# A change to a kernel

A Trainium2 kernel in raw Bass. Each change is traced through the code before it is run; then its result is given, and at the end why.

## The inputs

From the reference program:

~~~python
kernel_name = 'mk_perceiver_d1_seqx_r2_09b28c'
~~~

The reference program's inputs, by name, type and shape:

~~~text
x: float32 [8, 128, 512]
ctx_1024: float32 [8, 2048, 512]
L0_xattn_Wq: float32 [512, 512]
L0_xattn_Wk: float32 [512, 512]
L0_xattn_Wv: float32 [512, 512]
L0_xattn_Wo: float32 [512, 512]
L0_xattn_bo: float32 [512]
L0_attn_wq: float32 [512, 1024]
L0_attn_wk_down: float32 [512, 64]
L0_attn_wv_down: float32 [512, 64]
L0_attn_wk_up: float32 [32, 128]
L0_attn_wv_up: float32 [32, 128]
L0_attn_wo: float32 [1024, 512]
L0_ffn_Wg: float32 [512, 8]
L0_ffn_Wu: float32 [8, 512, 1024]
L0_ffn_Wd: float32 [8, 1024, 512]
L0_ffn_W1: float32 [512, 1024]
L0_ffn_W2: float32 [1024, 512]
~~~

## The kernel

This version passes the check below. Parts that the changes do not touch are left out, as marked.

~~~python
from contextlib import ExitStack
import concourse.bass as bass
from concourse import mybir
F32 = mybir.dt.float32
F32R = mybir.dt.float32r
U32 = mybir.dt.uint32
ALU = mybir.AluOpType
ACT = mybir.ActivationFunctionType
AX_X = mybir.AxisListType.X
P = 128
EPS = 1e-5
B, T, D = 8, 128, 512
M = 2048
XH, XD = 8, 64
SH, SKV, SD, LAT = 8, 2, 128, 32
REP = SH // SKV
E, F = 8, 1024
MAX_TILES = B * T // P + (2 * B * T - E) // P + E
ROWS = MAX_TILES + 2
DC = D // P
PAIRS = XH // 2
QT = 512
NQ = M // QT
MT = M // P
# ... lines 25 to 27 left out
CH = 8
# ... lines 29 to 37 left out
def cross_attention(nc, x_ap, ctx_ap, wq_ap, wk_ap, wv_ap, wxo_ap, q_dram, o_dram, rows_dram, wxo, wxo_in, stage, on,
                    o_early):
    with ExitStack() as ctx:
        def sb(name, shape, dt):
# ... lines 42 to 48 stand in the diff
        ctx_h = sb("ctx_h", [P, 2, DC, QT], F32R)
# ... lines 50 to 62 stand in the diff
        mcol = sb("mcol", [P, XH], F32)
        stats = sb("stats", [P, B, 6], F32)
        mv = sb("mv", [P, B, 2], F32)
        rstd = sb("rstd", [P, B], F32)
        wq = s[:, 0:DC, 4:8, :].rearrange("p c a n -> p c (a n)")
# ... lines 68 to 85 stand in the diff
        x_in = [sem("x_in0"), sem("x_in1")]
        wq_in = sem("wq_in")
        wk_in = [sem("wk_in0"), sem("wk_in1")]
# ... lines 89 to 92 left out
        wk_split = sem("wk_split")
        ident_ok = sem("ident_ok")
        ones_ok = sem("ones_ok")
        zero_ok = sem("zero_ok")
# ... lines 97 to 104 left out
        q_lo = sem("q_lo")
        q_stored = sem("q_stored")
        q_in = sem("q_in")
        raw_in = [sem("raw_in0"), sem("raw_in1")]
        hi_done = sem("hi_done")
        split_done = sem("split_done")
        proj_done = sem("proj_done")
        k_hi = sem("k_hi")
# ... lines 113 to 122 stand in the diff
        diag_done = sem("diag_done")
        m_spread = sem("m_spread")
        shifted = sem("shifted")
# ... lines 126 to 132 stand in the diff
        on_done = sem("on_done")
        o_stored = sem("o_stored")
        HB = B // 2
        HT = HB * T
        ZB = 4
        LB = NQ * DC // 2
        NTH = {}
        for b in range(B):
            for kind, g in ("V0", "V1", "K0", "K1", "K2", "V2", "K3", "V3") if b == 0 else \
                    ("K0", "V0", "K1", "V1", "K2", "V2", "K3", "V3"):
                for i in range(4):
                    NTH[b, kind, int(g), i] = len(NTH)
        MADE = {n: key for key, n in NTH.items()}
        def projected(b, kind, g, i):
            return NTH[b, kind, g, i] + 1
        def group_spent(b, g):
            return 1 + max(NTH[b, "K", g, 3], NTH[b, "V", g, 3])
        def nth_k(b, g, p):
# ... lines 151 to 158 stand in the diff
            def load_ctx(b, k):
                sp.dma_start(stage[:, k % 2], ctx_ap[bass.ds(b, 1), k // 2, :, 2 * (k % 2):2 * (k % 2) + 2, :]
                             .rearrange("o p c m -> (o p) c m")).then_inc(raw_in[k % 2], 16)
            def next_ctx(b, k):
                sp.wait_ge(split_done, b * LB + (k - 1))
                load_ctx(b, k)
            def load_weight(raw, ap, i, count):
                sp.dma_start(raw[:, 2 * i:2 * i + 2, :], ap[2 * i * P:(2 * i + 2) * P, :].rearrange("(c p) n -> p c n", p=P)) \
                    .then_inc(count[i], 16)
            def store_queries(half):
                sp.wait_ge(q_lo, (half + 1) * PAIRS)
                for w in range(2):
                    sp.dma_start(q_dram[w, :, :, half * HT:(half + 1) * HT].rearrange("h p t -> p h t"),
# ... lines 172 to 183 stand in the diff
            for i in range(2):
                load_weight(wv_raw, wv_ap, i, wv_in)
                load_ctx(0, i)
# ... lines 187 to 190 left out
            sp.dma_start(wq, wq_ap.rearrange("(c p) n -> p c n", p=P)).then_inc(wq_in, 16)
            for i in range(2):
                load_weight(wk_raw, wk_ap, i, wk_in)
# ... lines 194 to 202 stand in the diff
            sp.wait_ge(q_stored, 16 * 4)
            sp.wait_ge(zero_ok, 1)
            for b in range(1, B):
                for k in range(4):
                    next_ctx(b, k)
                sp.wait_ge(s_done, nth_s(b, 0, 0))
                load_queries(b)
                for k in range(4, LB):
                    next_ctx(b, k)
                store_out(b - 1)
                for n in range(B * T // P + (b - 1) * ZB, min(B * T // P + b * ZB, ROWS)):
                    sp.dma_start(rows_dram[n], wxo[:, 0, :]).then_inc(zeroed, 16)
            sp.wait_ge(zeroed, 16 * (ROWS - B * T // P))
            sp.wait_ge(l_done, LASTB)
            sp.dma_start(wxo[:, :, :], wxo_ap.rearrange("(c p) n -> p c n", p=P)).then_inc(wxo_in, 16)
            sp.wait_ge(split_done, B * LB)
            sp.wait_ge(o_stored, 16 * LASTB)
            sp.dma_start(stage[:, :, :, :].rearrange("p a c n -> p (a c) n"),
                         o_dram[0:HB].rearrange("s p h t -> p s (h t)")).then_inc(o_early, 16)
            sp.wait_ge(wxo_in, 16)
        @block.gpsimd
        def _(pool):
            pool.sem_inc(split_done, 2)
# ... lines 226 to 251 stand in the diff
                nc.gpsimd.tensor_tensor(rstd[:, seqs], rstd[:, seqs], mhalf[:, :].broadcast_to([P, HB]), ALU.pow) \
                    .then_inc(rstd_done, 1)
            steps = [0]
            def link(ins):
                steps[0] += 1
                ins.then_inc(tree_step, 1)
                pool.wait_ge(tree_step, steps[0])
            def tree(b, h):
                room = tree_room(b)
                parts = [s[:, h, 4 * i:4 * i + 4, :].rearrange("p c t -> p (c t)") for i in range(4)]
                pool.wait_ge(exp_done, 2 * (b * XH + h + 1))
                if b + h:
                    pool.wait_ge(sum_done, b * XH + h)
                if h == 0 and b:
                    pool.wait_ge(l_done, b)
                link(nc.gpsimd.tensor_tensor(room, parts[0], parts[1], ALU.add))
                link(nc.gpsimd.tensor_tensor(room, room, parts[2], ALU.add))
                link(nc.gpsimd.tensor_tensor(room, room, parts[3], ALU.add))
                link(nc.gpsimd.tensor_tensor(room[:, 0:2 * T], room[:, 0:2 * T], room[:, 2 * T:4 * T], ALU.add))
                nc.gpsimd.tensor_tensor(sum_room(b, h), room[:, 0:T], room[:, T:2 * T], ALU.add).then_inc(sum_done, 1)
            split_ctx(0, 2)
# ... lines 273 to 280 stand in the diff
                    split_ctx(b, k)
                if b < LASTB:
                    for k in range(4):
                        split_ctx(b + 1, k)
                for h in range(XH if b < LASTB else XH // 2):
                    tree(b, h)
        @block.tensor
        def _(pe):
            def three(out, w_hi, w_lo, m_hi, m_lo, arrive=None):
                for c in range(DC):
                    if arrive:
                        arrive(c)
                    for k, (w, m) in enumerate(((w_hi, m_hi), (w_hi, m_lo), (w_lo, m_hi))):
                        mm = nc.tensor.matmul(out, w(c), m(c), start=(c + k == 0), stop=(c == DC - 1 and k == 2))
                return mm
            def await_bank(n):
# ... lines 297 to 303 stand in the diff
                if c % 2 == 0:
                    pe.wait_ge(wv_split, c // 2 + 1)
                    pe.wait_ge(first_split, c // 2 + 1)
            def arrive_ctx(b, g):
                def arrive(c):
                    if c % 2 == 0:
                        pe.wait_ge(split_done, b * LB + 2 * g + (c // 2 + 1))
                return arrive
            def project_k(b, g, p):
                n = NTH[b, "K", g, p]
                await_bank(n)
                if b == g == p == 0:
                    pe.wait_ge(wk_split, 2)
                h, l = ctx_h[:, g % 2], ctx_l[:, g % 2]
                cols = slice(p * P, (p + 1) * P)
                three(ps_p[:, n % 2, :], lambda c: wk[:, 0, c, cols], lambda c: wk[:, 1, c, cols],
                      lambda c: h[:, c, :], lambda c: l[:, c, :],
                      arrive_ctx(b, g) if p == 0 else None).then_inc(proj_done, 1)
            def project_v(b, g, t):
                n = NTH[b, "V", g, t]
                await_bank(n)
                h, l = ctx_h[:, g % 2], ctx_l[:, g % 2]
                rows = slice(t * P, (t + 1) * P)
# ... lines 327 to 349 stand in the diff
                nc.tensor.matmul(max_room(p), ones_r[:, :], diag[:, p % 2].rearrange("p e t -> p (e t)"),
                                 start=True, stop=True).then_inc(m_spread, 1)
            def values(b, p):
                if p == 0:
                    pe.wait_ge(v_copied, nth_v(b, NQ - 1, 3) + 1)
                    pe.wait_ge(on_done, b)
                for half in range(2):
                    pe.wait_ge(exp_done, 2 * (b * XH + 2 * p + 1) + half + 1)
                    for t in range(8 * half, 8 * half + 8):
                        for e in range(2):
                            h = 2 * p + e
                            mm = nc.tensor.matmul(ps_o[e * XD:(e + 1) * XD, p, :],
# ... lines 362 to 375 stand in the diff
                if i >= 2:
                    pe.wait_ge(xT_copied, n - 1)
                elif half:
                    pe.wait_ge(q_lo, 3 + i)
                for c in range(DC):
                    mm = nc.tensor.transpose(spare[i % 2][:, c * P:(c + 1) * P], x_all[:, n, c * P:(c + 1) * P], ident[:, :])
                mm.then_inc(xT_done, 1)
            def queries(n):
# ... lines 384 to 387 left out
                if p >= 2:
                    pe.wait_ge(q_lo, n - 1)
                for c in range(DC):
                    mm = nc.tensor.matmul(spare[p % 2], wq[:, c, p * P:(p + 1) * P], xnT[:, c, :],
                                          start=(c == 0), stop=(c == DC - 1))
                mm.then_inc(qp_done, 1)
# ... lines 394 to 407 stand in the diff
            def last_group(b):
                def largest(t):
                    if t == 1:
                        turn_max(b, 0)
                    if t == 2:
                        spread_max(b, 0)
# ... lines 414 to 420 stand in the diff
            for t in range(4):
                project_v(0, 1, t)
# ... lines 423 to 436 left out
            values_and_scores(0, 2)
            last_group(0)
            for b in range(1, B):
# ... lines 440 to 459 stand in the diff
                last_group(b)
            for p in range(1, PAIRS):
                turn_max(LASTB, p)
            for p in range(1, PAIRS):
# ... lines 464 to 470 stand in the diff
                act.wait_ge(arrived, 16)
                nc.scalar.activation(hi, raw, ACT.Copy).then_inc(first_hi, 1)
            def query_hi(n):
                half, p = n // PAIRS, n % PAIRS
                act.wait_ge(qp_done, n + 1)
                if n == PAIRS:
                    act.wait_ge(q_stored, 16 * 2)
# ... lines 478 to 509 stand in the diff
                    part = s[:, h, 8 * j:8 * j + 8, :]
                    nc.scalar.activation(part, part, ACT.Exp, scale=X_SCALE).then_inc(exp_done, 1)
# ... lines 512 to 539 stand in the diff
                    query_hi(t - 2)
            for p in range(PAIRS):
# ... lines 542 to 568 stand in the diff
        def _(dve):
            for i in range(2):
                part = slice(2 * i, 2 * i + 2)
                dve.wait_ge(first_hi, 2 * i + 1)
                nc.vector.tensor_tensor(wv[:, 1, part, :], wv_raw[:, part, :], wv[:, 0, part, :], ALU.subtract) \
                    .then_inc(wv_split, 1)
                dve.wait_ge(first_hi, 2 * i + 2)
                nc.vector.tensor_tensor(ctx_l[:, 0, part, :], stage[:, i], ctx_h[:, 0, part, :], ALU.subtract) \
                    .then_inc(first_split, 1)
            def statistics(half):
# ... lines 579 to 583 left out
                for i, n in enumerate(seqs):
# ... lines 585 to 587 left out
                nc.vector.tensor_scalar(rstd[:, half * HB:(half + 1) * HB], mv[:, half * HB:(half + 1) * HB, 1], EPS,
                                        None, ALU.add).then_inc(bn_done, 1)
            def normalise(half):
                dve.wait_ge(rstd_done, half + 1)
                for n in range(half * HB, (half + 1) * HB):
                    nc.vector.tensor_scalar(x_all[:, n, :], x_all[:, n, :], mv[:, n, 0:1], rstd[:, n:n + 1],
                                            ALU.subtract, ALU.mult).then_inc(xn_done, 1)
            def copy_xT(n):
# ... lines 596 to 599 left out
                nc.vector.tensor_copy(xnT[:, :, i * T:(i + 1) * T], spare[i % 2].rearrange("p (c t) -> p c t", c=DC)) \
                    .then_inc(xT_copied, 1)
            def query_low(n):
                p = n % PAIRS
                dve.wait_ge(q_hi, n + 1)
# ... lines 605 to 645 stand in the diff
                                        ALU.max).then_inc(mcol_done, 1)
# ... lines 647 to 655 stand in the diff
                nc.vector.tensor_tensor(s[:, h], s[:, h], largest_score, ALU.subtract).then_inc(shifted, 1)
            def output(b):
# ... lines 658 to 660 left out
                nc.vector.reciprocal(on[:, :, :].rearrange("p h t -> p (h t)"), ps_m[:, :]).then_inc(r_done, 1)
                dve.wait_ge(r_done, b + 1)
                dve.wait_ge(pv_done, (b + 1) * PAIRS)
# ... lines 664 to 672 stand in the diff
            normalise(0)
            for n in range(HB):
                copy_xT(n)
            statistics(1)
# ... lines 677 to 679 left out
            for p in range(PAIRS):
                key_low(0, 0, p)
                if p < 2:
                    query_low(p + 2)
                else:
                    copy_xT(2 * p)
# ... lines 686 to 706 stand in the diff
                key_low(b, 0, 0)
                diagonal(b - 1, 1)
                diagonal(b - 1, 2)
                key_low(b, 0, 1)
# ... lines 711 to 739 stand in the diff
            diagonal(LASTB, 2)
            shift(LASTB, 1)
# ... lines 742 to 751 stand in the diff
    with ExitStack() as ctx:
        def sb(name, shape, dt=F32):
            return ctx.enter_context(nc.sbuf_tensor(name, shape, dt))
        def sem(name):
            return ctx.enter_context(nc.semaphore(name))
        HB = B // 2
# ... lines 758 to 772 left out
        ident = sb("ident2", [P, P])
# ... lines 774 to 787 left out
        sums = sb("sums2", [P, 2, SKV, REP])
# ... lines 789 to 799 left out
        def raw_part(i, flat=True):
            part = wxo[:, 2 * (i % 2):2 * (i % 2) + 2, :]
# ... lines 802 to 853 left out
        def bank(name):
# ... lines 855 to 869 left out
        def copy(ins, name):
            ins.then_inc(copied[PLACE[name][0]], 1)
# ... lines 872 to 889 left out
        exp_done = sem("exp_done2")
# ... lines 891 to 896 left out
        def _(sp):
            sp.dma_start(bo[:, :], bo_ap.rearrange("(a n) -> a n", a=1).broadcast_to([P, D])).then_inc(bo_in, 16)
# ... lines 899 to 906 left out
            for i in range(CH):
# ... lines 908 to 911 left out
                sp.dma_start(raw_part(i, False), weight_source(up_ap[0], down_ap[0], i)) \
                    .then_inc(raw_in[i], 16)
            for i in range(CH):
                sp.wait_ge(raw_in[i], 16)
        @block.gpsimd
        def _(pool):
            pool.memset(mhalf[:, :], -0.5).then_inc(consts, 1)
            pool.memset(ident[:, :], 0.0).then_inc(consts, 1)
            pool.memset(mask[:, :], 0.0).then_inc(consts, 1)
            pool.memset(one[:, :], 1.0).then_inc(one_set, 1)
# ... lines 922 to 927 left out
            for s in range(B):
                pool.wait_ge(x_got[s // HB], 16)
                nc.gpsimd.tensor_tensor(x2[:, s, :], x2[:, s, :], bo[:, :], ALU.add).then_inc(xb_done, 1)
# ... lines 931 to 936 left out
            def split(i):
                pool.wait_ge(raw_in[i], 16)
                nc.gpsimd.tensor_tensor(weight_chunk(hu, hd, i), raw_part(i),
                                        one[:, 0:1].broadcast_to([P, F]), ALU.mult).then_inc(hi_done, 1)
                pool.wait_ge(hi_done, i + 1)
                nc.gpsimd.tensor_tensor(weight_chunk(lu, ld, i), raw_part(i), weight_chunk(hu, hd, i),
                                        ALU.subtract).then_inc(lo_done, 1)
# ... lines 944 to 951 left out
        def _(pe):
# ... lines 953 to 960 left out
            def cross_out(s):
# ... lines 962 to 964 left out
                rows = o_first[:, s] if s < HB else o_mid[:, s - HB] if s < B - 1 else on[:, :, :]
# ... lines 966 to 1022 left out
            def scores(s):
                half = s // HB
                for g in range(SKV):
                    name = f"sc{s}{g}"
                    await_copied(pe, f"kl{half}{g}")
                    await_copied(pe, f"ql{half}{g}")
                    await_empty(pe, name)
                    nc.tensor.matmul(bank(name), ident_r[:, :], mask_r[:, :, :].rearrange("p r t -> p (r t)"),
                                     start=True, stop=False)
                    fill(nc.tensor.matmul(bank(name), qlT[:, g, s * T:(s + 1) * T], kl[:, s % HB, g, :],
                                          start=False, stop=True), name)
# ... lines 1034 to 1056 left out
            def up_high(t, n):
# ... lines 1058 to 1060 left out
                pe.wait_ge(hi_done, DC)
# ... lines 1062 to 1079 left out
            def down_high(t):
                await_empty(pe, f"dn{t}")
                pe.wait_ge(hi_done, CH)
# ... lines 1083 to 1162 left out
        def _(act):
# ... lines 1164 to 1173 left out
            def spread_keys(half, g):
                name = f"kl{half}{g}"
                await_filled(act, name)
                for r in range(REP):
                    rows = slice(r * LAT, (r + 1) * LAT)
                    ins = nc.scalar.activation(kl[rows, :, g, r * T:(r + 1) * T],
                                               bank(name)[rows, :].rearrange("p (s t) -> p s t", s=HB), ACT.Copy)
                copy(ins, name)
            def exps(s):
                par = s % 2
                for g in range(SKV):
                    act.wait_ge(nmx_done, s * SKV + (g + 1))
                    for r in range(REP):
                        ins = nc.scalar.activation(sm[:, par, g, r, :], bank(f"sc{s}{g}")[:, r * T:(r + 1) * T],
# ... lines 1188 to 1196 left out
            nc.scalar.activation(ident_r[:, :], ident[:, :], ACT.Copy).then_inc(rounded, 1)
# ... lines 1198 to 1203 left out
            for c in range(DC):
                nc.scalar.activation(wkd4[:, c].rearrange("p g (r l) -> p g r l", r=REP),
                                     wkd[:, c, :].rearrange("p (g l) -> p g l", g=SKV).unsqueeze(2)
                                     .broadcast_to([P, SKV, REP, LAT]), ACT.Copy).then_inc(wkd4_done, 1)
# ... lines 1208 to 1252 left out
        def _(dve):
# ... lines 1254 to 1268 left out
            def add(name, s):
# ... lines 1270 to 1332 left out
def experts(nc, room, stage, on, up_ap, down_ap, out_ap, rows_dram, meta_dram, x2, xn3, logits, hu0, hd0, lu0, ld0,
            rowT_h, rowT_l, gT_h, gT_l, raw_in, hi_done, lo_done):
    with ExitStack() as ctx:
        def sb(name, shape, dt=F32):
            return ctx.enter_context(nc.sbuf_tensor(name, shape, dt))
        def sem(name):
            return ctx.enter_context(nc.semaphore(name))
        FC = F // P
        NT = B * T // P
# ... lines 1342 to 1348 left out
        ident, before, ones = on[:, 0, :], on[:, 1, :], on[:, 2, :]
# ... lines 1350 to 1362 left out
        top = sb("top", [P, NT, 8])
# ... lines 1364 to 1407 left out
        def raw_part(i, flat=True):
            if i < DC:
                return raw_u[:, i, :]
            part = stage[:, i - DC] if i < DC + 2 else raw_e[:, 2 * (i - DC - 2):2 * (i - DC - 1), :]
            return part.rearrange("p f n -> p (f n)") if flat else part
        def bounds(eng, e):
            lo = eng.value_load(first_i[0:1, bass.ds(e, 1)], min_val=NT, max_val=MAX_TILES)
            hi = eng.value_load(first_i[0:1, bass.ds(e + 1, 1)], min_val=NT + 1, max_val=MAX_TILES)
# ... lines 1416 to 1440 left out
        def _(pool):
# ... lines 1442 to 1487 left out
            for e in range(E):
                lo, hi = bounds(pool, e)
# ... lines 1490 to 1627 left out
        def _(dve):
# ... lines 1629 to 1676 left out
            for k in range(2):
                link(nc.vector.tensor_copy(tags[:, k, :, 0].bitcast(U32), token[:, :]))
                ins = nc.vector.tensor_copy(tags[:, k, :, 1], weight[:, :, k])
# ... lines 1680 to 1724 left out
def perceiver_block(nc, x, ctx_t, xq, xk, xv, xo, xbo, sq, skd, svd, sku, svu, so, gate, up, down, out):
    q_dram = nc.dram_tensor("q_scratch", (2, PAIRS, P, B * T), F32, kind="Internal").ap()
# ... lines 1727 to 1729 left out
    with ExitStack() as ctx:
        wxo = ctx.enter_context(nc.sbuf_tensor("wxo", [P, PAIRS, D], F32))
        wxo_in = ctx.enter_context(nc.semaphore("wxo_in"))
        stage = ctx.enter_context(nc.sbuf_tensor("stage", [P, 2, 2, QT], F32))
        on = ctx.enter_context(nc.sbuf_tensor("on", [P, PAIRS, P], F32))
# ... lines 1735 to 1747 left out
        one = ctx.enter_context(nc.sbuf_tensor("one2", [P, 1], F32))
        raw_in = [ctx.enter_context(nc.semaphore(f"raw_in_w{i}")) for i in range(CH)]
        hi_done = ctx.enter_context(nc.semaphore("hi_done_w"))
# ... lines 1751 to 1781 left out
~~~

## The check

Each version is built for the chip and then run in the instruction-level simulator with its race detector on. The run must end, and the outputs must be finite and agree with the reference within bounds. A version can fail by a data race, a semaphore race, a deadlock, NaN or inf, wrong values, a read of memory that it has not written, or a refusal by the build. The simulator fills memory that was never written with NaN and refuses most reads of bytes that still belong to an earlier tile. The race detector takes semaphore waits and drains, with what follows from them, as order. Queue order serves between TensorE's matmuls and transposes, except in the row-tile case below; on another engine it does not order a compute instruction's write after an earlier compute instruction's read, whatever the distance. It also counts as data races, when nothing orders them, two engines on one PSUM bank and 32-partition quadrant, reads included; two matmuls from different row tiles of one tiling mode into one bank and quadrant; and two Pool instructions in which different Q7 cores both read or both write the same 16 partitions, the cores being counted from each operand's start partition. A wait on an engine's compute instruction covers its earlier compute instructions. Most reads of SBUF or PSUM bytes last written under another tensor's name are refused, padding included.

## Change 1, to the kernel above

~~~diff
--- before.py
+++ after.py
@@ -42,7 +42,7 @@
             return ctx.enter_context(nc.sbuf_tensor(name, shape, dt))
         def sem(name):
             return ctx.enter_context(nc.semaphore(name))
-        RING = MT + 4
+        RING = MT + 3
         LASTB = B - 1
         wk = sb("wk", [P, 2, DC, D], F32R)
         wv = sb("wv", [P, 2, DC, D], F32R)
@@ -50,13 +50,11 @@
         ctx_l = sb("ctx_l", [P, 2, DC, QT], F32R)
         kT = sb("kT", [P, 2, PAIRS, QT], F32R)
         vt = sb("vt", [P, RING, D], F32)
-        q2 = sb("q2", [P, XH, 2, T], F32R)
+        q2 = sb("q2", [P, PAIRS, 2, 2, T], F32R)
         s = sb("s", [P, XH, MT, T], F32)
-        pm = sb("pm", [P, XH, T], F32)
-        pmx = sb("pmx", [P, 2, T], F32)
+        top = sb("s_top", [P, PAIRS, 2, 2, T], F32)
         diag = sb("diag", [P, 2, 2, P], F32R)
         ident = sb("ident", [P, P], F32)
-        ones = sb("ones", [P, XD], F32)
         ones_r = sb("ones_r", [P, P], F32R)
         one = sb("one", [P, 1], F32)
         mhalf = sb("mhalf", [P, 1], F32)
@@ -68,18 +66,20 @@
         xnT = s[:, DC:2 * DC, 4:8, :].rearrange("p c a n -> p c (a n)")
         q_parts = s[:, :, 8:12, :].rearrange("p (w h) a n -> p w h (a n)", w=2)
         x_all = s[:, :, 12:16, :].rearrange("p n a t -> p n (a t)")
-        wv_raw = vt[:, MT - DC:MT, :]
-        wk_raw = vt[:, MT:MT + DC, :]
+        wv_raw = vt[:, RING - 2 * DC:RING - DC, :]
+        wk_raw = vt[:, RING - DC:RING, :]
+        ones = ones_r[:, 0:XD].bitcast(F32)
+        SPENT = B * MT % RING
         def tree_room(b):
-            return wxo[:, 1, :] if b < LASTB else vt[:, 8, :]
+            return wxo[:, 1, :] if b < LASTB else vt[:, SPENT, :]
         def sum_room(b, h):
-            room = wxo[:, 2:4, :] if b < LASTB else vt[:, 9:11, :]
+            room = wxo[:, 2:4, :] if b < LASTB else vt[:, SPENT + 1:SPENT + 3, :]
             return room.rearrange("p a n -> p (a n)")[:, h * T:(h + 1) * T]
         ps_p = ctx.enter_context(nc.psum_tensor("ps_p", [P, 2, 512], F32))
         ps_s = ctx.enter_context(nc.psum_tensor("ps_s", [P, 4, 512], F32))
         ps_m = ctx.enter_context(nc.psum_tensor("ps_m", [P, 512], F32))
         ps_o = ctx.enter_context(nc.psum_tensor("ps_o", [P, PAIRS, P], F32))
-        ps_ab = ps_s[:, :, :].rearrange("p (u k) (i w t) -> p u (k i) w t", u=2, i=2, w=2)
+        ps_e = ps_s[:, :, :].rearrange("p k (i e t) -> p k i e t", i=2, e=2)
         spare = [ps_m[:, :], ps_o[:, :, :].rearrange("p h t -> p (h t)")]
         def max_room(p):
             return ps_s[:, p, 0:2 * T] if p else ps_m[:, 0:2 * T]
@@ -113,10 +113,8 @@
         k_lo = sem("k_lo")
         v_copied = sem("v_copied")
         s_done = sem("s_done")
-        a_copied = sem("a_copied")
-        s_summed = sem("s_summed")
-        part_max = sem("part_max")
-        old_max = sem("old_max")
+        s_copied = sem("s_copied")
+        max_done = sem("max_done")
         pm_done = sem("pm_done")
         t_done = sem("t_done")
         mcol_done = sem("mcol_done")
@@ -126,7 +124,8 @@
         exp_done = sem("exp_done")
         tree_step = sem("tree_step")
         sum_done = sem("sum_done")
-        late_sum = sem("late_sum")
+        q_zero = sem("q_zero")
+        wk_hi = sem("wk_hi")
         pv_done = sem("pv_done")
         l_done = sem("l_done")
         r_done = sem("r_done")
@@ -151,8 +150,8 @@
             return (b * NQ + g) * PAIRS + p
         def nth_v(b, g, t):
             return (b * NQ + g) * 4 + t
-        def nth_s(b, g, h):
-            return (b * NQ + g) * XH + h
+        def nth_s(b, g, p):
+            return (b * NQ + g) * PAIRS + p
         block = ctx.enter_context(nc.Block())
         @block.sync
         def _(sp):
@@ -172,12 +171,11 @@
                                  q_parts[:, w]).then_inc(q_stored, 16)
             def load_queries(b):
                 for w in range(2):
-                    d = q2[:, :, w, :].bitcast(F32).rearrange("p (h e) t -> p h e t", e=2)
                     for e in range(2):
-                        for to in range(2):
-                            sp.dma_start(d[to * XD:(to + 1) * XD, :, e, :],
-                                         q_dram[w, :, e * XD:(e + 1) * XD, bass.ds(b * T, T)]
-                                         .rearrange("h p t -> p h t")).then_inc(q_in, 16)
+                        rows = slice(e * XD, (e + 1) * XD)
+                        sp.dma_start(q2[rows, :, w, e, :].bitcast(F32),
+                                     q_dram[w, :, rows, bass.ds(b * T, T)].rearrange("h p t -> p h t") if b else
+                                     q_parts[rows, w, :, 0:T]).then_inc(q_in, 16)
             def store_out(b):
                 sp.wait_ge(on_done, b + 1)
                 sp.dma_start(o_dram[b], on[:, :, :]).then_inc(o_stored, 16)
@@ -194,9 +192,10 @@
             sp.dma_start(x_all[:, HB:B], x_ap[HB:B].rearrange("b t d -> t b d")).then_inc(x_in[1], 16)
             for k in range(4, 6):
                 next_ctx(0, k)
+            sp.wait_ge(q_lo, PAIRS)
+            sp.wait_ge(q_zero, 4)
+            load_queries(0)
             store_queries(0)
-            sp.wait_ge(q_stored, 16 * 2)
-            load_queries(0)
             for k in range(6, 8):
                 next_ctx(0, k)
             store_queries(1)
@@ -226,26 +225,22 @@
             pool.memset(one[:, :], 1.0).then_inc(ident_ok, 1)
             pool.memset(wxo[:, 0, :], 0.0).then_inc(zero_ok, 1)
             pool.memset(mhalf[:, :], -0.5).then_inc(ident_ok, 1)
-            pool.memset(ones[:, :], 1.0).then_inc(ident_ok, 1)
             pool.memset(ident[:, :], 0.0).then_inc(ident_ok, 1)
-            pool.wait_ge(ident_ok, 4)
+            pool.wait_ge(ident_ok, 3)
             pool.affine_select(out=ident[:, :], in_=ident[:, :], compare_op=ALU.not_equal, fill=1.0, base=0,
                                pattern=[[-1, P]], channel_multiplier=1).then_inc(ident_ok, 1)
             nc.gpsimd.tensor_tensor(ones_r[:, :], one[:, 0:1].broadcast_to([P, P]), one[:, 0:1].broadcast_to([P, P]),
                                     ALU.mult).then_inc(ones_ok, 1)
-            splits = [0]
-            def split(hi, lo, raw, done):
-                nc.gpsimd.tensor_tensor(hi, raw, one[:, 0:1].unsqueeze(2).broadcast_to([P, 2, QT]),
-                                        ALU.mult).then_inc(hi_done, 1)
-                splits[0] += 1
-                pool.wait_ge(hi_done, splits[0])
+            pool.wait_ge(zero_ok, 1)
+            for p in range(PAIRS):
+                nc.gpsimd.tensor_tensor(q2[:, p].rearrange("p w e t -> p (w e t)"), wxo[:, 0, :],
+                                        one[:, 0:1].broadcast_to([P, 4 * T]), ALU.mult).then_inc(q_zero, 1)
+            def rest(lo, raw, hi, done):
                 nc.gpsimd.tensor_tensor(lo, raw, hi, ALU.subtract).then_inc(done, 1)
             def split_ctx(b, k):
                 g, c = k // 2, 2 * (k % 2)
-                if c == 0 and (b or g >= 2):
-                    pool.wait_ge(proj_done, group_spent(b, g - 2) if g >= 2 else group_spent(b - 1, g + 2))
-                pool.wait_ge(raw_in[k % 2], 16 * (b * (LB // 2) + k // 2 + 1))
-                split(ctx_h[:, g % 2, c:c + 2, :], ctx_l[:, g % 2, c:c + 2, :], stage[:, k % 2], split_done)
+                pool.wait_ge(hi_done, b * LB + k - 1)
+                rest(ctx_l[:, g % 2, c:c + 2, :], stage[:, k % 2], ctx_h[:, g % 2, c:c + 2, :], split_done)
             def root(half):
                 pool.wait_ge(bn_done, (2 * HB + 1) * (half + 1))
                 seqs = slice(half * HB, (half + 1) * HB)
@@ -273,8 +268,9 @@
             root(0)
             split_ctx(0, 3)
             for i in range(2):
-                pool.wait_ge(wk_in[i], 16)
-                split(wk[:, 0, 2 * i:2 * i + 2, :], wk[:, 1, 2 * i:2 * i + 2, :], wk_raw[:, 2 * i:2 * i + 2, :], wk_split)
+                part = slice(2 * i, 2 * i + 2)
+                pool.wait_ge(wk_hi, i + 1)
+                rest(wk[:, 1, part, :], wk_raw[:, part, :], wk[:, 0, part, :], wk_split)
             root(1)
             for b in range(B):
                 for k in range(4, LB):
@@ -297,7 +293,7 @@
                 if n >= 2:
                     b, kind, g, i = MADE[n - 2]
                     if kind == "K":
-                        pe.wait_ge(k_lo, 2 * (nth_k(b, g, i) + 1))
+                        pe.wait_ge(k_lo, nth_k(b, g, i) + 1)
                     else:
                         pe.wait_ge(v_copied, nth_v(b, g, i) + 1)
             def arrive_first(c):
@@ -327,23 +323,24 @@
                 three(ps_p[:, n % 2, :], lambda c: h[:, c, rows], lambda c: l[:, c, rows],
                       lambda c: wv[:, 0, c, :], lambda c: wv[:, 1, c, :],
                       None if t or b else arrive_first if g == 0 else arrive_ctx(b, g)).then_inc(proj_done, 1)
-            def scores(b, g, h):
-                n = nth_s(b, g, h)
-                pe.wait_ge(k_lo, 2 * (nth_k(b, g, h // 2) + 1))
-                pe.wait_ge(q_in, (b + 1) * (16 * 8))
+            def scores(b, g, p):
+                n = nth_s(b, g, p)
+                pe.wait_ge(k_lo, nth_k(b, g, p) + 1)
+                pe.wait_ge(q_in, (b + 1) * (16 * 4))
                 if n >= 2:
-                    pe.wait_ge(s_summed, n - 1)
+                    pe.wait_ge(max_done, 2 * (n - 1))
                 for i in range(4):
-                    mm = nc.tensor.matmul(ps_ab[:, n % 2, i].rearrange("p w t -> p (w t)"),
-                                          kT[:, h % 2, h // 2, i * P:(i + 1) * P],
-                                          q2[:, h].rearrange("p w t -> p (w t)"), start=True, stop=True)
+                    out = ps_e[:, 2 * (n % 2) + i // 2, i % 2].rearrange("p e t -> p (e t)")
+                    for c, (w, m) in enumerate(((0, 0), (0, 1), (1, 0))):
+                        mm = nc.tensor.matmul(out, kT[:, w, p, i * P:(i + 1) * P],
+                                              q2[:, p, m].rearrange("p e t -> p (e t)"), start=(c == 0), stop=(c == 2))
                 mm.then_inc(s_done, 1)
             def turn_max(b, p):
-                pe.wait_ge(pm_done, b * XH + 2 * (p + 1))
+                pe.wait_ge(pm_done, b * PAIRS + p + 1)
                 if p:
-                    pe.wait_ge(s_summed, nth_s(b, NQ - 1, XH - 1) + 1)
+                    pe.wait_ge(max_done, 2 * (nth_s(b, NQ - 1, PAIRS - 1) + 1))
                 for e in range(2):
-                    mm = nc.tensor.transpose(max_room(p)[:, e * T:(e + 1) * T], pm[:, 2 * p + e, :], ident[:, :])
+                    mm = nc.tensor.transpose(max_room(p)[:, e * T:(e + 1) * T], top[:, p, 0, e, :], ident[:, :])
                 mm.then_inc(t_done, 1)
             def spread_max(b, p):
                 pe.wait_ge(diag_done, b * PAIRS + p + 1)
@@ -362,14 +359,17 @@
                                                   vt[:, (b * MT + t) % RING, h * XD:(h + 1) * XD], s[:, h, t, :],
                                                   start=(t == 0), stop=(t == MT - 1))
                 mm.then_inc(pv_done, 1)
-            def sums(b):
-                pe.wait_ge(sum_done, (b + 1) * XH if b < LASTB else b * XH + XH // 2)
-                if b == LASTB:
-                    pe.wait_ge(late_sum, XH // 2)
-                for h in range(XH):
-                    mm = nc.tensor.matmul(ps_m[h % 2 * XD:(h % 2 + 1) * XD, h // 2 * T:(h // 2 + 1) * T], ones[:, :],
-                                          sum_room(b, h), start=True, stop=True)
+            def sum_place(h):
+                return ps_m[h % 2 * XD:(h % 2 + 1) * XD, h // 2 * T:(h // 2 + 1) * T]
+            def sums(b, heads):
+                pe.wait_ge(sum_done, b * XH + len(heads))
+                for h in heads:
+                    mm = nc.tensor.matmul(sum_place(h), ones, sum_room(b, h), start=True, stop=True)
                 mm.then_inc(l_done, 1)
+            def sums_of_chunks(p):
+                for t in range(MT):
+                    for h in (2 * p, 2 * p + 1):
+                        nc.tensor.matmul(sum_place(h), ones, s[:, h, t, :], start=(t == 0), stop=(t == MT - 1))
             def turn_x(n):
                 half, i = n // HB, n % HB
                 pe.wait_ge(xn_done, n + 1)
@@ -394,14 +394,12 @@
             def keys_and_scores(b, g, also=None):
                 for p in range(PAIRS):
                     project_k(b, g, p)
-                    scores(b, g - 1, 2 * p)
-                    scores(b, g - 1, 2 * p + 1)
+                    scores(b, g - 1, p)
                     if also:
                         also(p)
             def values_and_scores(b, g, also=None):
                 for t in range(4):
-                    scores(b, g, 2 * t)
-                    scores(b, g, 2 * t + 1)
+                    scores(b, g, t)
                     project_v(b, g, t)
                     if also:
                         also(t)
@@ -414,7 +412,7 @@
                 for p in range(PAIRS):
                     project_k(b, NQ - 1, p)
                 values_and_scores(b, NQ - 1, largest)
-            pe.wait_ge(ident_ok, 5)
+            pe.wait_ge(ident_ok, 4)
             pe.wait_ge(ones_ok, 1)
             for t in range(4):
                 project_v(0, 0, t)
@@ -440,20 +438,16 @@
                 for p in range(PAIRS):
                     project_k(b, 0, p)
                     if p == 0:
-                        turn_max(b - 1, 1)
-                        turn_max(b - 1, 2)
-                    if p == 1:
-                        turn_max(b - 1, 3)
-                        spread_max(b - 1, 1)
-                    if p == 2:
-                        spread_max(b - 1, 2)
-                        spread_max(b - 1, 3)
+                        for i in range(1, PAIRS):
+                            turn_max(b - 1, i)
+                    else:
+                        spread_max(b - 1, p)
                 for t in range(4):
                     project_v(b, 0, t)
                 for p in range(PAIRS):
                     values(b - 1, p)
                 keys_and_scores(b, 1)
-                values_and_scores(b, 1, lambda t: sums(b - 1) if t == 1 else None)
+                values_and_scores(b, 1, lambda t: sums(b - 1, range(XH)) if t == 1 else None)
                 for p in range(PAIRS):
                     project_k(b, 2, p)
                 values_and_scores(b, 2)
@@ -464,7 +458,9 @@
                 spread_max(LASTB, p)
             for p in range(PAIRS):
                 values(LASTB, p)
-            sums(LASTB)
+                if p >= PAIRS // 2:
+                    sums_of_chunks(p)
+            sums(LASTB, range(XH // 2))
         @block.scalar
         def _(act):
             def first_part(hi, raw, arrived):
@@ -478,32 +474,33 @@
                 nc.scalar.activation(q_parts[:, 0, p, :].bitcast(F32R), spare[p % 2], ACT.Copy).then_inc(q_hi, 1)
             def key_hi(b, g, p):
                 act.wait_ge(proj_done, projected(b, "K", g, p))
-                n = nth_s(b, g, 2 * p) - XH
+                n = nth_s(b, g, p) - PAIRS
                 if n >= 0:
-                    act.wait_ge(s_done, n + 2)
-                bank = ps_p[:, NTH[b, "K", g, p] % 2]
-                nc.scalar.activation(kT[0:XD, 0, p, :], bank[0:XD], ACT.Copy).then_inc(k_hi, 1)
-                nc.scalar.activation(kT[XD:P, 1, p, :], bank[XD:P], ACT.Copy).then_inc(k_hi, 1)
+                    act.wait_ge(s_done, n + 1)
+                nc.scalar.activation(kT[:, 0, p, :], ps_p[:, NTH[b, "K", g, p] % 2], ACT.Copy).then_inc(k_hi, 1)
             def copy_v(b, g, t):
                 act.wait_ge(proj_done, projected(b, "V", g, t))
                 if b:
-                    act.wait_ge(pv_done, PAIRS * (b if g else b - 1))
+                    act.wait_ge(pv_done, PAIRS * (b if g or t == 3 else b - 1))
                 nc.scalar.activation(vt[:, nth_v(b, g, t) % RING, :], ps_p[:, NTH[b, "V", g, t] % 2], ACT.Copy) \
                     .then_inc(v_copied, 1)
-            def copy_score(b, g, h):
-                n = nth_s(b, g, h)
+            def copy_score(b, g, p):
+                n = nth_s(b, g, p)
                 act.wait_ge(s_done, n + 1)
                 if b and g == 0:
-                    act.wait_ge(pv_done, (b - 1) * PAIRS + h // 2 + 1)
-                    act.wait_ge(sum_done, (b - 1) * XH + h + 1)
-                if b == h == 0:
+                    act.wait_ge(pv_done, (b - 1) * PAIRS + p + 1)
+                    act.wait_ge(sum_done, (b - 1) * XH + 2 * (p + 1))
+                if b == p == 0:
                     if g == 1:
                         act.wait_ge(qp_done, 2 * PAIRS)
                     if g == 2:
                         act.wait_ge(q_stored, 16 * 4)
                     if g == 3:
                         act.wait_ge(xT_done, B)
-                nc.scalar.activation(s[:, h, 4 * g:4 * g + 4, :], ps_ab[:, n % 2, :, 0, :], ACT.Copy).then_inc(a_copied, 1)
+                for k in range(2):
+                    c = 4 * g + 2 * k
+                    nc.scalar.activation(s[:, 2 * p:2 * p + 2, c:c + 2, :].rearrange("p e i t -> p i e t"),
+                                         ps_e[:, 2 * (n % 2) + k], ACT.Copy).then_inc(s_copied, 1)
             def exps(b, h):
                 act.wait_ge(shifted, b * XH + h + 1)
                 for j in range(2):
@@ -512,28 +509,32 @@
             def keys_and_scores(b, g, also=None):
                 for p in range(PAIRS):
                     key_hi(b, g, p)
-                    copy_score(b, g - 1, 2 * p)
-                    copy_score(b, g - 1, 2 * p + 1)
+                    copy_score(b, g - 1, p)
                     if also:
                         also(p)
             def values_and_scores(b, g):
                 for t in range(4):
-                    copy_score(b, g, 2 * t)
-                    copy_score(b, g, 2 * t + 1)
+                    copy_score(b, g, t)
                     copy_v(b, g, t)
-            def last_groups(b):
-                for p in range(PAIRS):
-                    key_hi(b, 2, p)
-                values_and_scores(b, 2)
-                for p in range(PAIRS):
-                    key_hi(b, 3, p)
-                values_and_scores(b, 3)
+            def round_ctx(b, ks):
+                for k in ks:
+                    g, c = k // 2, 2 * (k % 2)
+                    if c == 0 and (b or g >= 2):
+                        act.wait_ge(proj_done, group_spent(b, g - 2) if g >= 2 else group_spent(b - 1, g + 2))
+                    act.wait_ge(raw_in[k % 2], 16 * (b * (LB // 2) + k // 2 + 1))
+                    nc.scalar.activation(ctx_h[:, g % 2, c:c + 2, :], stage[:, k % 2], ACT.Copy).then_inc(hi_done, 1)
             for i in range(2):
                 part = slice(2 * i, 2 * i + 2)
                 first_part(wv[:, 0, part, :], wv_raw[:, part, :], wv_in[i])
                 first_part(ctx_h[:, 0, part, :], stage[:, i], raw_in[i])
-            for t in range(4):
+            copy_v(0, 0, 0)
+            round_ctx(0, (2, 3))
+            for t in range(1, 4):
                 copy_v(0, 0, t)
+            for i in range(2):
+                part = slice(2 * i, 2 * i + 2)
+                act.wait_ge(wk_in[i], 16)
+                nc.scalar.activation(wk[:, 0, part, :], wk_raw[:, part, :], ACT.Copy).then_inc(wk_hi, 1)
             for t in range(4):
                 copy_v(0, 1, t)
                 if t >= 2:
@@ -542,27 +543,42 @@
                 key_hi(0, 0, p)
                 if p < 2:
                     query_hi(p + 2)
+            round_ctx(0, (4, 5))
             keys_and_scores(0, 1, lambda p: query_hi(PAIRS + p))
+            round_ctx(0, (6, 7))
             keys_and_scores(0, 2)
             values_and_scores(0, 2)
+            round_ctx(1, (0, 1))
             for p in range(PAIRS):
                 key_hi(0, 3, p)
             values_and_scores(0, 3)
+            round_ctx(1, (2, 3))
             for b in range(1, B):
-                key_hi(b, 0, 0)
                 exps(b - 1, 0)
-                key_hi(b, 0, 1)
-                key_hi(b, 0, 2)
+                for p in range(3):
+                    key_hi(b, 0, p)
                 exps(b - 1, 1)
                 key_hi(b, 0, 3)
-                for t in range(4):
+                for t in range(3):
                     copy_v(b, 0, t)
                     exps(b - 1, t + 2)
-                for h in range(6, XH):
+                for h in range(5, XH):
                     exps(b - 1, h)
+                copy_v(b, 0, 3)
+                round_ctx(b, (4, 5))
                 keys_and_scores(b, 1)
                 values_and_scores(b, 1)
-                last_groups(b)
+                round_ctx(b, (6, 7))
+                for p in range(PAIRS):
+                    key_hi(b, 2, p)
+                values_and_scores(b, 2)
+                if b < LASTB:
+                    round_ctx(b + 1, (0, 1))
+                for p in range(PAIRS):
+                    key_hi(b, 3, p)
+                values_and_scores(b, 3)
+                if b < LASTB:
+                    round_ctx(b + 1, (2, 3))
             for h in range(XH):
                 exps(LASTB, h)
         @block.vector
@@ -605,41 +621,25 @@
                 nc.vector.tensor_tensor(q_parts[:, 1, p, :].bitcast(F32R), spare[p % 2], q_parts[:, 0, p, :], ALU.subtract) \
                     .then_inc(q_lo, 1)
             def key_low(b, g, p):
-                bank = ps_p[:, NTH[b, "K", g, p] % 2]
-                n = 2 * nth_k(b, g, p)
+                n = nth_k(b, g, p)
                 dve.wait_ge(k_hi, n + 1)
-                nc.vector.tensor_tensor(kT[XD:P, 0, p, :], bank[0:XD], kT[0:XD, 0, p, :], ALU.subtract).then_inc(k_lo, 1)
-                dve.wait_ge(k_hi, n + 2)
-                nc.vector.tensor_tensor(kT[0:XD, 1, p, :], bank[XD:P], kT[XD:P, 1, p, :], ALU.subtract).then_inc(k_lo, 1)
-            def add_low(b, g, h):
-                n = nth_s(b, g, h)
-                dve.wait_ge(a_copied, n + 1)
-                part = s[:, h, 4 * g:4 * g + 4, :]
-                nc.vector.tensor_tensor(part, part, ps_ab[:, n % 2, :, 1, :], ALU.add).then_inc(s_summed, 1)
-            parts = [0]
-            olds = [0]
-            news = [0]
-            read = [None, None]
-            def max_two(b, h):
-                dve.wait_ge(s_summed, nth_s(b, 1, h) + 1)
-                olds[0] += 1
-                nc.vector.tensor_reduce(pm[:, h, :], s[:, h, 0:8, :].rearrange("p c t -> p t c"), AX_X, ALU.max) \
-                    .then_inc(old_max, 1)
-            def max_group(b, g, heads, count):
-                for h in heads:
-                    dve.wait_ge(s_summed, nth_s(b, g, h) + 1)
-                    if read[h % 2]:
-                        dve.wait_ge(*read[h % 2])
-                    parts[0] += 1
-                    nc.vector.tensor_reduce(pmx[:, h % 2, :], s[:, h, 4 * g:4 * g + 4, :].rearrange("p c t -> p t c"),
-                                            AX_X, ALU.max).then_inc(part_max, 1)
-                for i, h in enumerate(heads):
-                    dve.wait_ge(part_max, parts[0] - len(heads) + i + 1)
-                    dve.wait_ge(old_max, olds[0])
-                    nc.vector.tensor_tensor(pm[:, h, :], pm[:, h, :], pmx[:, h % 2, :], ALU.max).then_inc(count, 1)
-                    made = olds if count is old_max else news
-                    made[0] += 1
-                    read[h % 2] = (count, made[0])
+                nc.vector.tensor_tensor(kT[:, 1, p, :], ps_p[:, NTH[b, "K", g, p] % 2], kT[:, 0, p, :], ALU.subtract) \
+                    .then_inc(k_lo, 1)
+            def max_scores(b, g, p):
+                n = nth_s(b, g, p)
+                for k in range(2):
+                    dve.wait_ge(s_copied, 2 * n + k + 1)
+                    if g or k:
+                        dve.wait_ge(max_done, 2 * (n if k else n - PAIRS + 1) + k)
+                    bank = ps_e[:, 2 * (n % 2) + k]
+                    if g or k:
+                        ins = nc.vector.tensor_tensor(top[:, p], bank, top[:, p], ALU.max)
+                    else:
+                        ins = nc.vector.tensor_copy(top[:, p], bank)
+                    ins.then_inc(max_done, 1)
+            def max_pair(b, p):
+                dve.wait_ge(max_done, 2 * (nth_s(b, NQ - 1, p) + 1))
+                nc.vector.tensor_tensor(top[:, p, 0], top[:, p, 0], top[:, p, 1], ALU.max).then_inc(pm_done, 1)
             def diagonal(b, p):
                 dve.wait_ge(t_done, b * PAIRS + p + 1)
                 nc.vector.tensor_reduce(mcol[:, 2 * p:2 * p + 2], max_room(p).rearrange("p (e t) -> p e t", e=2), AX_X,
@@ -647,9 +647,10 @@
                 dve.wait_ge(mcol_done, b * PAIRS + p + 1)
                 if p >= 2:
                     dve.wait_ge(m_spread, b * PAIRS + p - 1)
-                nc.vector.tensor_tensor(diag[:, p % 2], ident[:, :].unsqueeze(1).broadcast_to([P, 2, P]),
-                                        mcol[:, 2 * p:2 * p + 2].unsqueeze(2).broadcast_to([P, 2, P]), ALU.mult) \
-                    .then_inc(diag_done, 1)
+                for e in range(2):
+                    ins = nc.vector.tensor_scalar(diag[:, p % 2, e, :], ident[:, :], mcol[:, 2 * p + e:2 * p + e + 1], None,
+                                                  ALU.mult)
+                ins.then_inc(diag_done, 1)
             def shift(b, h):
                 dve.wait_ge(m_spread, b * PAIRS + h // 2 + 1)
                 largest_score = max_room(h // 2)[:, h % 2 * T:(h % 2 + 1) * T].unsqueeze(1).broadcast_to([P, MT, T])
@@ -664,9 +665,8 @@
                 nc.vector.tensor_tensor(on[:, :, :], ps_o[:, :, :], on[:, :, :], ALU.mult).then_inc(on_done, 1)
             def last_group(b):
                 for t in range(4):
-                    for h in (2 * t, 2 * t + 1):
-                        add_low(b, NQ - 1, h)
-                    max_group(b, NQ - 1, (2 * t, 2 * t + 1), pm_done)
+                    max_scores(b, NQ - 1, t)
+                    max_pair(b, t)
                     if t == 1:
                         diagonal(b, 0)
             statistics(0)
@@ -686,21 +686,15 @@
                     copy_xT(2 * p + 1)
             for p in range(PAIRS):
                 key_low(0, 1, p)
-                add_low(0, 0, 2 * p)
-                add_low(0, 0, 2 * p + 1)
+                max_scores(0, 0, p)
                 query_low(PAIRS + p)
             for p in range(PAIRS):
                 key_low(0, 2, p)
-                add_low(0, 1, 2 * p)
-                add_low(0, 1, 2 * p + 1)
+                max_scores(0, 1, p)
             for t in range(4):
-                add_low(0, 2, 2 * t)
-                add_low(0, 2, 2 * t + 1)
-                max_two(0, 2 * t)
-                max_two(0, 2 * t + 1)
+                max_scores(0, 2, t)
             for p in range(PAIRS):
                 key_low(0, 3, p)
-                max_group(0, 2, (2 * p, 2 * p + 1), old_max)
             last_group(0)
             for b in range(1, B):
                 shift(b - 1, 0)
@@ -711,29 +705,23 @@
                 shift(b - 1, 1)
                 diagonal(b - 1, 3)
                 key_low(b, 0, 2)
+                shift(b - 1, 2)
                 key_low(b, 0, 3)
-                for h in range(2, XH):
+                for h in range(3, XH):
                     shift(b - 1, h)
                 for p in range(PAIRS):
                     key_low(b, 1, p)
-                    add_low(b, 0, 2 * p)
-                    add_low(b, 0, 2 * p + 1)
+                    max_scores(b, 0, p)
                 for t in range(4):
-                    add_low(b, 1, 2 * t)
-                    add_low(b, 1, 2 * t + 1)
-                    max_two(b, t)
+                    max_scores(b, 1, t)
                     if t == 2:
                         output(b - 1)
                 for p in range(PAIRS):
                     key_low(b, 2, p)
-                    max_two(b, 4 + p)
                 for t in range(4):
-                    add_low(b, 2, 2 * t)
-                    add_low(b, 2, 2 * t + 1)
-                    max_group(b, 2, (t,), old_max)
+                    max_scores(b, 2, t)
                 for p in range(PAIRS):
                     key_low(b, 3, p)
-                    max_group(b, 2, (4 + p,), old_max)
                 last_group(b)
             shift(LASTB, 0)
             diagonal(LASTB, 1)
@@ -742,10 +730,6 @@
             diagonal(LASTB, 3)
             for h in range(2, XH):
                 shift(LASTB, h)
-            for h in range(XH // 2, XH):
-                dve.wait_ge(exp_done, 2 * (LASTB * XH + h + 1))
-                nc.vector.tensor_reduce(sum_room(LASTB, h), s[:, h, :, :].rearrange("p c t -> p t c"), AX_X, ALU.add) \
-                    .then_inc(late_sum, 1)
             output(LASTB)
 def self_attention(nc, x_ap, bo_ap, wxo, wxo_in, wq_ap, wkd_ap, wvd_ap, wku_ap, wvu_ap, wo_ap, wg_ap, up_ap, down_ap,
                    o_dram, o_early, stage, on, x2, xn3, logits, hu, hd, lu, ld, rowT_h, rowT_l, gT_h, gT_l, raw_in, hi_done, lo_done, one):
~~~

### Trace

1. The diff, in order.
 - Sizes: `RING` 20→19; `q2` is reshaped at equal size; `pm`, `pmx` and `ones` go; `top` ("s_top") comes.
 - Views: `wv_raw` is vt 11:15, `wk_raw` is vt 15:19, `ones` is a view of `ones_r`, rooms start at `SPENT`, and `ps_e` replaces `ps_ab`.
 - Semaphores: `s_copied`, `max_done`, `q_zero`, `wk_hi` are new; `a_copied`, `s_summed`, `part_max`, `old_max`, `late_sum` go. `nth_s` counts pairs.
 - SP: `load_queries` uses 4 DMAs, and batch 0 reads `q_parts` in SBUF before `store_queries(0)`.
 - Pool: `ident_ok` falls to 4, `q2` is zeroed, and only low parts are made.
 - PE: three matmuls per score block, `top` is transposed, `sums` takes heads, `sums_of_chunks` is added.
 - ACT: pair copies, `round_ctx`, `wk_hi`, and a new place for `copy_v(b,0,3)`.
 - DVE: full-height `key_low`, `max_scores`, `max_pair`, two `tensor_scalar` per diagonal, no late sums.

2. Space, since large tensors already fill SBUF. Five of 16384 (wk, wv, ctx_h, ctx_l, kT) = 81920; vt 38912; q2 8192; s 65536; top 8192; diag 2048; ident and ones_r 1024; small ones 328: total 206152. The outer wxo, stage and on add 18432, giving 224584. The version before is 8192−7424 = 768 less, 223816. Active size is 229376, so 4792 remain before padding and left-out outer tensors. The Trainium skill's SBUF page gives about 208 KiB (212992) after descriptor scratch. The earlier sum already exceeds that and was built, so that reserve does not bind here. Padding is under a hundred bytes. A small risk stays because outer lines are left out.

3. Ring. Does `copy_v` overwrite live values? Write n replaces n−19. At b=1, t=0..2 go to slots 16,17,18, never holding V. At t=3, n=19 replaces chunk 0 of batch 0, and `b if g or t == 3 else b - 1` waits `pv_done` 4. At b=7, t=0 is n=112, replacing 93 (batch 5), with a wait for 24; t=3 replaces 96 (batch 6), with a wait for 28. All are covered.
 `SPENT` = 128 % 19 = 14. Batch 7 uses 17,18,0..13, so 14,15,16 are free. They held batch 6 chunks 13..15. `tree(7,0)` waits `exp_done`, and ACT had waited `pv_done` of batch 6 in `copy_score(7,0,p)`. Closed.
 Raw weights: slot 11 is first overwritten by `copy_v(0,2,3)` and 15 by `copy_v(0,3,3)`. Their projections follow `wv_split` and `wk_split`, so both raw reads are over.

4. Does the late `copy_v(b,0,3)` deadlock? It needs all `values(b-1,p)`. PE reaches them after `project_v(b,0,3)`, whose bank needs only `copy_v(b,0,1)`. ACT issues all `exps(b-1,·)` first. `project_k(b,1,1)` needs V(b,0,3), but only after values. No cycle.

5. Queries at batch 0. SP waits `q_lo` 4 and `q_zero` 4, so `q_parts` is written and all of `q2` is zero. Four DMAs give `q_in` 64, which `scores` awaits as `(b + 1) * (16 * 4)`. Could `query_hi(4)` overwrite `q_parts` while this DMA reads it? `q_stored` 32 counts the stores, not the `q_in` loads. ACT, however, issues `copy_score(0,0,0)` before it and waits `s_done` 1; PE had waited `q_in` 64. DVE's `query_low(4)` follows `q_hi` 5. Closed by `act.wait_ge(s_done, n + 1)`.
 Later loads wait `s_done` ≥ nth_s(b,0,0) = 16b, all scores of batch b−1. The off-diagonal halves keep the Pool zeros, because the DMA rows for e are only `e * XD` onward.

6. Scores. Block i goes to bank 2*(n%2)+i//2, half i%2, 256 columns. The terms are hi·hi, hi·lo, lo·hi; lo·lo is negligible. The second half's start clears bits of the bank, but the first group is finished and its data stays. K is the full 128 rows, so no row tiles arise. PE waits `max_done` 2(n−1), i.e. everything through n−2; each max waited on `s_copied`, so ACT's read is included. ACT may read bank k=1 while DVE reads k=0: different banks. The copy lands at c = 4g+2k for heads 2p, 2p+1, matching i.

7. `top`. For k=1 the wait is 2n+1; for k=0, g>0 it is 2(n−3), exactly the same pair's last group. At g=0, k=0 nothing is waited but `s_copied`. Does the new copy race with the old `max_pair` or with the PE transpose? Every `diagonal(b-1,p)` precedes it and waits `t_done`, set after PE waited `pm_done` and read `top`. Closed. `max_pair` waits on both maxima. `turn_max` p≥1 waits for all of the batch's maxima before reusing banks 1..3.

8. Score banks after spreading. `scores(b,0,0)` overwrites bank 1, read by shifts of heads 2 and 3. PE has passed `values(b-1,3)`, which waited `exp_done` of every head, hence `shifted`. Closed. `copy_score(b,0,p)` waits `pv_done` and `sum_done` 8(b−1)+2(p+1), covering both heads.

9. Context rounding. Count for (b,k) on ACT is 8b+k−1: (0,2)→1, (0,7)→6, (1,0)→7, (7,7)→62. ACT's calls keep that order. Pool waits for this value, then reads stage and `ctx_h`. The old `ctx_l` is safe since ACT waited `group_spent`. `split_done` reaches 2+62 = 64 = B*LB.
 Cycle test: ACT `round_ctx(b,(4,5))` comes before the copies that need the trees. SP's loads 4,5 need `split_done` 8b+3 and 8b+4, made by Pool before `trees(b-1)`. Loads 6,7 need Pool after the trees, and ACT asks for them only after `values_and_scores(b,1)`. Loads of b+1 need `store_out(b-1)`, whose output comes at V1. At start, ACT takes (2,3) after `copy_v(0,0,0)`, and `wk_hi` precedes K0. SP lines 187 to 190 are left out but unchanged. No cycle appears.

10. Batch turn on DVE, PE and ACT. shift 0 → exps 0 → key_hi 0 → key_low 0 → diagonals 1,2. PE's turns 1..3 need only `pm_done` and `max_done`. Diagonal 3 needs `m_spread` +2, from `spread_max` 1 after `project_k` 1. key_low 2 needs key_hi 2, which ACT reaches before exps 1. shift 2 needs `m_spread` +2. key_low 3 needs exps 1, whose shift is already issued. This proceeds.
 The two `tensor_scalar` use an fp32 [P,1] pointer into F32R; `diag_done` on the second covers the first.

11. Final sums. `sums_of_chunks(2)` and `(3)` follow values, whose half=1 wait covers both heads. Heads h and h+1 write partitions 0..63 and 64..127, different quadrants, so the interleaved starts do not clear each other's bits (the Trainium skill's PSUM page, per bank × quadrant). `sums(7, range(4))` waits 60 and writes other columns after those groups end. `l_done` then gains its eighth increment, and the PE queue covers the chunk sums. `ps_m` was last read by shifts 0,1, ordered through `exp_done`.

12. `ident_ok`: one, mhalf, ident make 3, then `affine_select` makes 4, which PE awaits. `ones` has its bytes written under `ones_r` and PE waits `ones_ok`. wxo chunk 0 is zero before the `q2` writes, by `zero_ok`.

13. Forecast: no fault is found. The riskiest access is the SBUF read of `q_parts` by DMA, closed by `q_in` through `s_done`. The remaining doubt is the space in left-out outer lines and an ordering outside the printed code.

Verdict before the run: it passes the check (chance of passing: 87 in 100).

### Result

The version passed the check. It also gave the right result on a Trainium2 chip.

## Why change 1 passed

A near version deadlocked:

~~~text
DeadlockException: Deadlock detected!
simulate(): machine quiescent with 51 timeline(s) still parked — deadlock:
  core 0 I-105: parked on SemWait { wait: SyncWait { sync_type: semaphore, id: 130, ant_name: Some("split_done"), wait_mode: sem_ge_imm, wait_value: Some(13), wait_reg: None }, receive_overhead_ns: 0 }
  core 0 I-1919: parked on SemWait { wait: SyncWait { sync_type: semaphore, id: 133, ant_name: Some("k_lo"), wait_mode: sem_ge_imm, wait_value: Some(18), wait_reg: None }, receive_overhead_ns: 29 }
~~~

From that version to this one (the hunks that bear on the fault; 2 others are left out):

~~~diff
--- before.py
+++ after.py
@@ -406,6 +406,8 @@
             def last_group(b):
                 def largest(t):
-                    if t == 3:
+                    if t == 1:
                         turn_max(b, 0)
+                    if t == 2:
+                        spread_max(b, 0)
                 for p in range(PAIRS):
                     project_k(b, NQ - 1, p)
@@ -437,14 +439,8 @@
                     project_k(b, 0, p)
                     if p == 0:
-                        turn_max(b - 1, 1)
-                        turn_max(b - 1, 2)
-                    if p == 1:
-                        turn_max(b - 1, 3)
-                        spread_max(b - 1, 0)
-                    if p == 2:
-                        spread_max(b - 1, 1)
-                        spread_max(b - 1, 2)
-                    if p == 3:
-                        spread_max(b - 1, 3)
+                        for i in range(1, PAIRS):
+                            turn_max(b - 1, i)
+                    else:
+                        spread_max(b - 1, p)
                 for t in range(4):
                     project_v(b, 0, t)
@@ -559,8 +555,7 @@
             round_ctx(1, (2, 3))
             for b in range(1, B):
-                key_hi(b, 0, 0)
                 exps(b - 1, 0)
-                key_hi(b, 0, 1)
-                key_hi(b, 0, 2)
+                for p in range(3):
+                    key_hi(b, 0, p)
                 exps(b - 1, 1)
                 key_hi(b, 0, 3)
@@ -673,5 +668,6 @@
                     max_scores(b, NQ - 1, t)
                     max_pair(b, t)
-                diagonal(b, 0)
+                    if t == 1:
+                        diagonal(b, 0)
             statistics(0)
             normalise(0)
@@ -702,13 +698,15 @@
             last_group(0)
             for b in range(1, B):
+                shift(b - 1, 0)
                 key_low(b, 0, 0)
                 diagonal(b - 1, 1)
                 diagonal(b - 1, 2)
                 key_low(b, 0, 1)
-                shift(b - 1, 0)
+                shift(b - 1, 1)
+                diagonal(b - 1, 3)
                 key_low(b, 0, 2)
-                diagonal(b - 1, 3)
+                shift(b - 1, 2)
                 key_low(b, 0, 3)
-                for h in range(1, XH):
+                for h in range(3, XH):
                     shift(b - 1, h)
                 for p in range(PAIRS):
~~~

The tightest place is the batch turn, a ring between ACT and DVE. `exps(b - 1, 0)` waits for `shifted`, made by `shift(b - 1, 0)`. `key_low(b, 0, p)` waits for `k_hi`, made by `key_hi(b, 0, p)`.

In the near version ACT issues `key_hi(b, 0, 0)`, `exps(b - 1, 0)`, `key_hi(b, 0, 1)`, while DVE issues `key_low(b, 0, 1)` before `shift(b - 1, 0)`. At b = 1, `exps(0, 0)` needs a shift queued behind `key_low(1, 0, 1)`, which needs the `key_hi(1, 0, 1)` queued behind `exps(0, 0)`.

The message shows the consequences. `k_lo` 18 is exactly `key_low(1, 0, 1)`, since nth_k is 17; the waiter is likely PE's `await_bank` for `project_k(1, 0, 3)`. `split_done` 13 is SP's `next_ctx(1, 6)`. It needs Pool's `split_ctx(1, 4)`, hence ACT's `round_ctx(1, (4, 5))`, behind the stuck exps.

Here `shift(b - 1, 0)` comes first on DVE. Its `m_spread` comes from `spread_max(b, 0)` at t == 2 of `last_group`, fed by `diagonal(b, 0)` at t == 1. `shift(b - 1, 1)` likewise precedes `key_low(b, 0, 3)`, whose `key_hi` follows `exps(b - 1, 1)`.

The rule comes from the code: each queue issues in order, so waits across two queues must not close a ring.

The trace in hindsight. Step 10 decided it: it follows shift 0, exps 0, key_hi 0, key_low 0, then exps 1 before key_low 3, which is the kind of ring that locked the near version. It does not name where shift 0 gets its `m_spread`, though the printed `spread_max(b, 0)` supplies it.

The sums of 206152 and 224584 bytes, slots 14 to 16, `hi_done` 62 and `split_done` 64 all recount.

Step 2 left space open because outer tensors are left out; the pass settles that the build fits. Step 9 rested partly on unprinted SP lines; the pass settles that no deadlock lies there. Step 13 called the `q_parts` DMA read the riskiest access; the near run points to the batch turn instead.

To carry over. When softmax steps of one batch are interleaved with key projections of the next on two engines, write both queues side by side and check that each shift stands on DVE ahead of every `key_low` whose `key_hi` is queued on ACT behind that shift's exps.
